# Tanh state-space scan, layer norms and a routed expert mixture

A Trainium2 kernel in raw Bass, and a series of changes to it. Each change is traced through the code, then its result is given.

The Tensor and Scalar engines run a tanh recurrence over many runs at once: each `scan_step` adds the drive and the `AT` product in `ps_scan`, and a tanh writes the state. If the ends of the runs do not match their seeds within `MET`, branches under `runs_met == 0` redo the scan in sequence. The tiles are then taken in groups of `T4 = 4`: while the expert products of group `g` run, the `piece` functions prepare group `g + 1` through the C product, two layer norms and the router logits. From group 1 on, the C product is made of three fp16 products of `states16` and `C16`, which carry scales that `c_un` takes off. The engines are separate programs, and semaphore counts such as `c_done`, `states_high`, `states_low` and `weights_ready` order every exchange between them.

## The inputs

The reference program's inputs, by name, type and shape:

~~~text
L0_attn_x: float32 [2, 2048, 256]
L0_attn_A: float32 [128, 128]
L0_attn_B: float32 [128, 256]
L0_attn_C: float32 [256, 128]
L0_attn_D: float32 [256]
L0_attn_gamma: float32 [256]
L0_attn_beta: float32 [256]
L0_ffn_router_weight: float32 [8, 256]
L0_ffn_correction_bias: float32 [8]
L0_ffn_w_gate: float32 [8, 256, 128]
L0_ffn_w_up: float32 [8, 256, 128]
L0_ffn_w_down: float32 [8, 128, 256]
L0_ffn_sw_gate: float32 [256, 128]
L0_ffn_sw_up: float32 [256, 128]
L0_ffn_sw_down: float32 [128, 256]
~~~

## The kernel

This version passes the check below. Parts that the changes do not touch are left out, as marked.

~~~python
from contextlib import ExitStack
import concourse.bass as bass
from concourse import mybir
ALU = mybir.AluOpType
ACT = mybir.ActivationFunctionType
F32 = mybir.dt.float32
F16 = mybir.dt.float16
I32 = mybir.dt.int32
AX_X = mybir.AxisListType.X
RMAX = bass.bass_isa.ReduceOp.max
P = 128
LN_EPS = 1e-5
MET = 2.0 ** -20
def ssm_moe_kernel(nc, x, A, B, C, D, gamma, beta, router_weight, correction_bias,
                   w_gate, w_up, w_down, sw_gate, sw_up, sw_down, comb_dram, out):
    NB, S, DM = x.shape
    NS = A.shape[0]
    E, _, I = w_gate.shape
    KT = DM // P
    L = NB * S // P
    NCH = P // NB
    WARM = 4
    T4 = 4
    G = L // T4
    GT = T4 * P
    E1 = E + 1
    EPG = E // 2
    assert NS == P and I == P and DM == 2 * P and L % (2 * T4) == 0
    XS = 2.0 ** 11
    WTOP = 14
    with ExitStack() as ctx:
        def sb(name, shape, dt=F32):
            return ctx.enter_context(nc.sbuf_tensor(name, shape, dt))
        def sem(name):
            return ctx.enter_context(nc.semaphore(name))
        xres = sb("xres", [P, L, DM])
        xskip = sb("xskip", [P, L, DM])
        xT = sb("xT", [P, KT, L, P])
        states = sb("states", [P, L, P])
        run_state = sb("run_state", [P, 2, P])
        seed = sb("seed", [P, NB, NCH])
# ... lines 42 to 51 left out
        AT = sb("AT", [P, NS])
        BT = sb("BT", [P, KT, NS])
        CT = sb("CT", [P, KT, P])
# ... lines 55 to 101 left out
        bank = [ctx.enter_context(nc.psum_tensor(f"bank{i}", [P, 512], F32)) for i in range(8)]
# ... lines 103 to 116 left out
        skip_done, res_done = sem("skip_done"), sem("res_done")
        wmax_part, wmax_known, wstep, weights_ready = sem("wmax_part"), sem("wmax_known"), sem("wstep"), sem("weights_ready")
        w_high = [sem(f"w_high{i}") for i in range(5)]
        def ahead_sems(prefix):
            names = ("c_done y1_done st1_done mv1_done scaled1 z1_done st2_done mv2_done x2_ready "
                     "rstd1_ready rstd2_ready x2_turned x2_high x2_low logits_done th_done choice_step route_step").split()
            return {name: sem(prefix + name) for name in names}
        main, again = ahead_sems(""), ahead_sems("again_")
        again_up, again_rstd_step = sem("again_up"), sem("again_rstd_step")
        states_high, states_low, rstd_step, rstd3_ready = sem("states_high"), sem("states_low"), sem("rstd_step"), sem("rstd3_ready")
        comb_turned, combT_ready, comb_written = sem("comb_turned"), sem("combT_ready"), sem("comb_written")
        comb_in = [sem(f"comb_in{e}") for e in range(E)]
        up_done, silu_done, gu_done, h_done, h_high, h_low, down_done = (
            sem("up_done"), sem("silu_done"), sem("gu_done"), sem("h_done"),
            sem("h_high"), sem("h_low"), sem("down_done"))
        last_down = sem("last_down")
        z2_done, st3_done, mv3_done, out_ready, out_sent = (
            sem("z2_done"), sem("st3_done"), sem("mv3_done"), sem("out_ready"), sem("out_sent"))
        x_dram = x.rearrange("b s d -> (b s) d").rearrange("(p l) d -> p l d", l=L)
        out_dram = out.rearrange("b s d -> (b s) d").rearrange("(p l) d -> p l d", l=L)
        chunks = [L // T4 - 1] + list(range(L // T4 - 1))
        pairs = [c * T4 // 2 + j for c in chunks for j in range(T4 // 2)]
        WEIGHT_LOADS = [
            (w_gate.rearrange("e (k p) i -> p (e k) i", p=P), wg[:, 1:E1, :, :].rearrange("p e k i -> p (e k) i"),
             sw_gate.rearrange("(k p) i -> p k i", p=P), wg[:, 0, :, :]),
            (w_up.rearrange("e (k p) i -> p (e k) i", p=P), wu[:, 1:E1, :, :].rearrange("p e k i -> p (e k) i"),
             sw_up.rearrange("(k p) i -> p k i", p=P), wu[:, 0, :, :]),
            (w_down.rearrange("e i d -> i e d"), wd[:, 1:E1, :], sw_down, wd[:, 0, :])]
        NVEC = 3
        FIRST = 2
        HALVES = 2 * (len(pairs) - FIRST)
        PE_AT = {1: (0, 0), 2: (0, 1), 4: (1, 0), 5: (1, 1), 16: (4, 0), 17: (4, 1), 20: (5, 0), 21: (5, 1),
                 24: (6, 0), 25: (6, 1)}
        ACT_AT = {18: 5, 22: 6, 26: 7}
        UP_FROM = 26
        NUP = 2 * 3 * KT
        CHOICE_STEPS, STEPS = 10, 6
        block = ctx.enter_context(nc.Block())
        @block.sync
        def _(sp):
            def load_x(n):
                parts = [(0, 2, x_in[chunks[n]]), (2, 4, x_rest)] if n == 0 else [(0, 4, x_in[chunks[n]])]
                for t0, t1, arrived in parts:
                    part = slice(chunks[n] * T4 + t0, chunks[n] * T4 + t1)
                    sp.dma_start(xres[:, part, :], x_dram[:, part, :]).then_inc(arrived, 16)
            def load_weights(i):
                routed, to_routed, shared, to_shared = WEIGHT_LOADS[i]
                sp.dma_start(to_routed, routed).then_inc(w_in[i], 16)
                sp.dma_start(to_shared, shared).then_inc(w_in[i], 16)
            sp.dma_start(A_sb[:, :], A).then_inc(AB_in, 16)
            sp.dma_start(B_sb[:, :], B).then_inc(AB_in, 16)
            load_x(0)
            load_x(1)
            sp.dma_start(C_sb[:, :, :], C.rearrange("(k p) n -> p k n", p=P)).then_inc(Cr_in, 16)
            sp.dma_start(rw_sb[:, :], router_weight).then_inc(Cr_in, 16)
            sp.dma_start(D_bc[:, :], D.partition_broadcast(P)).then_inc(D_in, 16)
            load_x(2)
            load_weights(0)
            load_x(3)
# ... lines 176 to 184 left out
            def send(tile, count):
                sp.wait_ge(out_ready, tile + count)
                sp.dma_start(out_dram[:, bass.ds(tile, count), :], xskip[:, bass.ds(tile, count), :]).then_inc(out_sent, 16)
            def spread_comb(g):
                sp.wait_ge(combT_ready, g + 1)
                there = comb_dram[:, bass.ds(g * GT, GT)]
                sp.dma_start(there, combT[:, :]).then_inc(comb_written, 16)
                sp.wait_ge(comb_written, (g + 1) * 16)
                for e in range(E):
                    if not isinstance(g, int):
                        sp.wait_ge(h_done, (g - 1) * E + (e + 1))
                    sp.dma_start(comb_all[:, e, :], comb_dram[e, bass.ds(g * GT, GT)].partition_broadcast(P)
                                 ).then_inc(comb_in[e], 16)
# ... lines 198 to 205 left out
        def _(pe):
# ... lines 207 to 209 left out
            for k in range(KT):
                last = pe.transpose(ps_mats[0][:, (k + 1) * P:(k + 2) * P], B_sb[:, k * P:(k + 1) * P], ident[:, :])
            last.then_inc(AB_turned, 1)
            def turn_Cr():
                pe.wait_ge(Cr_in, 16 * 2)
                for k in range(KT):
                    pe.transpose(ps_mats[1][:, k * P:(k + 1) * P], C_sb[:, k, :], ident[:, :])
                for k in range(KT):
                    last = pe.transpose(ps_mats[1][:, KT * P + k * E:KT * P + (k + 1) * E], rw_sb[:, k * P:(k + 1) * P],
                                        ident[0:E, 0:E])
                last.then_inc(Cr_turned, 1)
            def turn_x(n, k):
                pair = pairs[n]
                pe.wait_ge(x_rest if n == 1 else x_in[pair * 2 // T4], 16)
                for j in range(2):
                    last = pe.transpose(ps_xT[(2 * n + k) % 4][:, j * P:(j + 1) * P],
                                        xres[:, pair * 2 + j, k * P:(k + 1) * P], ident[:, :])
                last.then_inc(xT_turned, 1)
            def drive(s, tile):
                if s % 2 == 0 and s < 2 * FIRST:
                    pe.wait_ge(xT_first, s + 2)
                elif s % 2 == 0 and s < L:
                    pe.wait_ge(xT_done, s - 2 * FIRST + 2)
                for k in range(KT):
                    pe.matmul(ps_scan[s % 2][:, 0:P], BT[:, k, :], xT[:, k, tile, :], start=(k == 0), stop=False)
            def scan_step(s, tiles, before):
                if s:
                    pe.wait_ge(scan_tanh, s)
                pe.matmul(ps_scan[s % 2][:, 0:P], AT[:, :], before, start=False, stop=True).then_inc(scan_mm, 1)
                if s + 1 < len(tiles):
                    drive(s + 1, tiles[s + 1])
            for n in range(FIRST):
                for k in range(KT):
                    turn_x(n, k)
            pe.wait_ge(AB_done, 1)
            pe.wait_ge(seed_clear, 2)
            seeds = seed[:, :, :].rearrange("p b c -> p (b c)")
            tiles = list(range(L - WARM, L)) + 2 * list(range(L))
            drive(0, tiles[0])
            for s in range(WARM + L):
                scan_step(s, tiles, seeds if s in (0, WARM) else run_state[:, (s - 1) % 2, :])
                if s < HALVES:
                    turn_x(FIRST + s // 2, s % 2)
                if s == WARM:
                    turn_Cr()
            def piece(e, g, par, sems, halves=(0, 1)):
                for half in halves:
                    if e in (0, 1):
                        if half == 0 and e == 1:
                            pe.wait_ge(sems["y1_done"], g * 2 + 1)
                        elif half == 0 and (not isinstance(g, int) or g):
                            pe.wait_ge(sems["th_done"], g)
                        elif half == 0:
                            pe.wait_ge(Cr_done, 2)
                        dst = ps_misc[:, half * DM:(half + 1) * DM]
                        t = 2 * e + half
                        if isinstance(g, int) and g == 0:
                            last = pe.matmul(dst, states[:, t, :], CT[:, :, :].rearrange("p k d -> p (k d)"),
                                             start=True, stop=True)
                        else:
                            pe.wait_ge(states_low, g)
                            for m, (ps, pc) in enumerate(((0, 0), (0, 1), (1, 0))):
                                last = pe.matmul(dst, states16[:, ps, t, :], C16[:, pc, :, :].rearrange("p k d -> p (k d)"),
                                                 start=(m == 0), stop=(m == 2))
                        last.then_inc(sems["c_done"], 1)
                    elif e in (4, 5):
                        if half == 0 and e == 4:
                            pe.wait_ge(sems["x2_ready"], g * T4 + 2)
                        elif half == 0:
                            pe.wait_ge(sems["x2_low"], g * 2 + 1)
                        for j in range(2):
                            pe.transpose(ps_misc[:, (half * 2 + j) * P:(half * 2 + j + 1) * P],
                                         x2[:, par, 2 * (e - 4) + j, half * P:(half + 1) * P],
                                         ident[:, :]).then_inc(sems["x2_turned"], 1)
                    elif e == 6:
                        if half == 0:
                            pe.wait_ge(sems["x2_low"], g * 2 + 2)
                        for t in (2 * half, 2 * half + 1):
                            n = 0
                            for px, pw in ((0, 0), (0, 1), (1, 0)):
                                for k in range(KT):
                                    last = pe.matmul(ps_misc[:, t * E:(t + 1) * E], x2T[:, par, px, k, t * P:(t + 1) * P],
                                                     rw16[:, pw, k, :], start=(n == 0), stop=(n == 3 * KT - 1))
                                    n += 1
                            last.then_inc(sems["logits_done"], 1)
            def up_products(e, par, b, of=range(NUP)):
                for n in of:
                    ps, w = ((ps_g[b], wg16), (ps_u[b], wu16))[n // (NUP // 2)]
                    m = n % (NUP // 2)
                    pw, px = ((0, 0), (0, 1), (1, 0))[m % 3]
                    last = pe.matmul(ps[:, :], w[:, pw, e, m // 3, :], x2T[:, par, px, m // 3, :],
                                     start=(m == 0), stop=(m == NUP // 2 - 1))
                return last
            def up(g, e, par, b):
                n = g * E1 + e
                if not isinstance(n, int) or n >= 2:
                    pe.wait_ge(gu_done, n - 1)
                if e == 0:
                    pe.wait_ge(main["x2_low"], g * 2 + 2)
                up_products(e, par, b).then_inc(up_done, 1)
            def early_up(n):
                last = up_products(n // NUP, 0, n // NUP, of=(n % NUP,))
                if n % NUP == NUP - 1:
                    last.then_inc(up_done, 1)
            n_up = 0
            for i in range(L):
                s = WARM + L + i
                scan_step(s, tiles, seeds if i == 0 else states[:, i - 1, :])
                if i in PE_AT:
                    e, half = PE_AT[i]
                    piece(e, 0, 0, main, halves=(half,))
                if i == UP_FROM:
                    pe.wait_ge(weights_ready, 4)
                if i >= UP_FROM:
                    for n in (n_up, n_up + 1):
                        early_up(n)
                    n_up += 2
            for n in range(n_up, 2 * NUP):
                early_up(n)
            pe.wait_ge(met_known, 1)
            runs_met = pe.value_load(met[0:1, 0:1], min_val=0, max_val=1)
            with pe.If(runs_met == 0):
                with pe.Fori(0, NCH) as c:
                    with pe.Fori(0, L // 2) as l:
                        for j in range(2):
                            for k in range(KT):
                                pe.matmul(ps_scan[j][:, 0:NB], BT[:, k, :],
                                                 xT[:, k, l * 2 + j, :].rearrange("p (b c) -> p c b", b=NB)[:, c, :],
                                                 start=(k == 0), stop=False)
                            pe.wait_ge(fb_tanh, c * L + l * 2 + (j + 1))
                            pe.matmul(ps_scan[j][:, 0:NB], AT[:, :], fb_state[:, 1 - j, :],
                                      start=False, stop=True).then_inc(fb_mm, 1)
                pe.wait_ge(fb_kept, NCH * L)
                for e in range(E1):
                    piece(e, 0, 0, again)
                for e in range(2):
                    up_products(e, 0, e).then_inc(again_up, 1)
                pe.wait_ge(again["route_step"], STEPS)
            def turn_comb(g):
                pe.wait_ge(main["route_step"], (g + 1) * STEPS)
                if not isinstance(g, int) or g:
                    pe.wait_ge(combT_ready, g)
                for t in range(T4):
                    last = pe.transpose(ps_comb[0:E, t * P:(t + 1) * P], comb[:, t, :], ident[:, :])
                last.then_inc(comb_turned, 1)
            def down_product(e, t, m, start=False):
                ph, pw = ((0, 0), (0, 1), (1, 0))[m]
                return pe.matmul(ps_y[t // 2][:, (t % 2) * DM:(t % 2 + 1) * DM],
                                 h16[:, e % 3, ph, t * P:(t + 1) * P], wd16[:, pw, e, :],
                                 start=start, stop=(e == E1 - 1 and m == 2), skip_group_check=True)
            def down(g, e):
                pe.wait_ge(h_low, g * E1 + (e + 1))
                if e == 0 and (not isinstance(g, int) or g):
                    pe.wait_ge(z2_done, 2 * g)
                for t in range(T4):
                    for m in range(3):
                        last = down_product(e, t, m, start=(e == 0 and t % 2 == 0 and m == 0))
                last.then_inc(down_done, 1)
            def group(g, par, first=False, final=False):
                for e in range(E1):
                    b = (par + e) % 2
                    if e < E1 - 1:
                        if e or not first:
                            up(g, e + 1, par, 1 - b)
                    elif not final:
                        up(g + 1, 0, 1 - par, 1 - b)
                        turn_comb(g + 1)
                    if e:
                        down(g, e - 1)
                    elif not first:
                        down(g - 1, E1 - 1)
                    if not final:
                        piece(e, g + 1, 1 - par, main)
            turn_comb(0)
            pe.wait_ge(weights_ready, 5)
            group(0, 0, first=True)
            group(1, 1)
            with pe.Fori(1, G // 2 - 1) as two:
                group(two * 2, 0)
                group(two * 2 + 1, 1)
            group(G - 2, 0)
            group(G - 1, 1, final=True)
            pe.wait_ge(h_high, G * E1)
            for t in range(T4):
                for m in range(2):
                    down_product(E1 - 1, t, m)
            pe.wait_ge(h_low, G * E1)
            for t in range(T4):
                down_product(E1 - 1, t, 2).then_inc(last_down, 1)
        @block.scalar
        def _(act):
            def piece(e, g, par, sems):
                if e in (5, 6):
                    half = e - 5
                    act.wait_ge(sems["x2_turned"], g * 8 + 4 * (half + 1))
                    nc.scalar.activation(
                        x2T[:, par, 0, :, half * 2 * P:(half + 1) * 2 * P],
                        ps_misc[:, :].rearrange("p (k t) -> p k t", k=KT), ACT.Copy, scale=XS).then_inc(sems["x2_high"], 1)
                elif e == 7:
                    act.wait_ge(sems["logits_done"], (g + 1) * T4)
                    if not isinstance(g, int) or g:
                        act.wait_ge(sems["choice_step"], g * CHOICE_STEPS)
                    nc.scalar.activation(th[:, :, :], ps_misc[:, 0:T4 * E].rearrange("p (t e) -> p t e", t=T4),
                                         ACT.Tanh, scale=l_un[:, 0:1]).then_inc(sems["th_done"], 1)
            act.wait_ge(seed_clear, 1)
            nc.scalar.activation(act_warm[:, :], seed[:, 0, 0:1], ACT.Silu)
            def step(s, dst):
                act.wait_ge(scan_mm, s + 1)
                nc.scalar.activation(dst, ps_scan[s % 2][:, 0:P], ACT.Tanh).then_inc(scan_tanh, 1)
            for s in range(WARM + L):
                if s in (WARM - 1, WARM + L - 1):
# ... lines 421 to 431 left out
            for i in range(L):
                step(WARM + L + i, states[:, i, :])
                if i in ACT_AT:
                    piece(ACT_AT[i], 0, 0, main)
            act.wait_ge(met_known, 1)
            runs_met = act.value_load(met[0:1, 0:1], min_val=0, max_val=1)
            with act.If(runs_met == 0):
                act.sem_inc(fb_tanh, 1)
                with act.Fori(0, NCH) as c:
                    with act.Fori(0, L // 2) as l:
                        for j in range(2):
                            act.wait_ge(fb_mm, c * L + l * 2 + (j + 1))
                            nc.scalar.activation(states[:, l * 2 + j, :].rearrange("p (b c) -> p c b", b=NB)[:, c, :],
                                                 ps_scan[j][:, 0:NB], ACT.Tanh).then_inc(fb_kept, 1)
                            nc.scalar.activation(fb_state[:, j, :], ps_scan[j][:, 0:NB], ACT.Tanh).then_inc(fb_tanh, 1)
# ... lines 447 to 449 left out
            def silu(g, e, b):
                n = g * E1 + e
                act.wait_ge(up_done, n + 1)
                if not isinstance(n, int) or n >= 2:
                    act.wait_ge(gu_done, n - 1)
                nc.scalar.activation(sg[:, b, :], ps_g[b][:, :], ACT.Silu, scale=g_un[:, 0:1]).then_inc(silu_done, 1)
            def high(g, e, b):
                n = g * E1 + e
                if e:
                    act.wait_ge(h_done, g * E + e)
                else:
                    act.wait_ge(gu_done, n + 1)
                if not isinstance(n, int) or n >= 3:
                    act.wait_ge(down_done, n - 2)
                nc.scalar.activation(h16[:, e % 3, 0, :], h[:, b, :], ACT.Copy).then_inc(h_high, 1)
            def copy_comb(g):
                act.wait_ge(comb_turned, g + 1)
                if not isinstance(g, int) or g:
                    act.wait_ge(comb_written, g * 16)
                nc.scalar.activation(combT[:, :], ps_comb[0:E, 0:GT], ACT.Copy).then_inc(combT_ready, 1)
            def group(g, par, first=False, final=False):
                for e in range(E1):
                    silu(g, e, (par + e) % 2)
                    if e == 0 and first:
                        copy_comb(0)
                    if e == 0 and not final:
                        act.wait_ge(main["c_done"], (g + 1) * T4)
                        nc.scalar.activation(states16[:, 0, :, :], states[:, bass.ds((g + 1) * T4, T4), :],
                                             ACT.Copy, scale=XS).then_inc(states_high, 1)
                    if e == 7 and not final:
                        piece(e, g + 1, 1 - par, main)
                    elif e == 8 and not final:
                        copy_comb(g + 1)
                    high(g, e, (par + e) % 2)
                    if e < 7 and not final:
                        piece(e, g + 1, 1 - par, main)
            group(0, 0, first=True)
            group(1, 1)
            with act.Fori(1, G // 2 - 1) as two:
                group(two * 2, 0)
                group(two * 2 + 1, 1)
            group(G - 2, 0)
            group(G - 1, 1, final=True)
        @block.vector
        def _(dve):
            nc.vector.memset(seed[:, :, :], 0.0).then_inc(seed_clear, 1)
            nc.vector.memset(fb_state[:, :, :], 0.0).then_inc(seed_clear, 1)
            dve.wait_ge(AB_turned, 1)
            nc.vector.tensor_copy(AT[:, :], ps_mats[0][:, 0:P])
            nc.vector.tensor_copy(BT[:, :, :].rearrange("p k n -> p (k n)"), ps_mats[0][:, P:(KT + 1) * P]).then_inc(AB_done, 1)
            UN = 2.0 ** -WTOP / XS
            HS = 2.0 ** 15 / (DM * DM * 4)
            WEIGHTS = [
# ... lines 503 to 505 left out
                (3, wd[:, :, :].rearrange("p e d -> p (e d)"), wd16[:, :, :, :].rearrange("p a e d -> p a (e d)")),
                (4, CT[:, :, :].rearrange("p k d -> p (k d)"), C16[:, :, :, :].rearrange("p a k d -> p a (k d)"))]
            def greatest(i):
                nc.vector.tensor_reduce(wmax[:, i:i + 1], WEIGHTS[i][1], AX_X, ALU.max,
                                        apply_absolute_value=True).then_inc(wmax_part, 1)
# ... lines 511 to 527 left out
            def split(i):
                _, flat, parts = WEIGHTS[i]
                nc.vector.tensor_scalar(parts[:, 0, :], flat, wscale[:, i:i + 1], None, ALU.mult).then_inc(w_high[i], 1)
                dve.wait_ge(w_high[i], 1)
                nc.vector.scalar_tensor_tensor(parts[:, 1, :], flat, wscale[:, i:i + 1], parts[:, 0, :],
                                               ALU.mult, ALU.subtract).then_inc(weights_ready, 1)
            for n in range(FIRST):
                for k in range(KT):
# ... lines 536 to 539 left out
            nc.vector.tensor_copy(rwT[:, :, :].rearrange("p k n -> p (k n)"),
                                  ps_mats[1][:, KT * P:KT * P + KT * E]).then_inc(Cr_done, 1)
            nc.vector.tensor_copy(CT[:, :, :].rearrange("p k n -> p (k n)"),
                                  ps_mats[1][:, 0:KT * P]).then_inc(Cr_done, 1)
            dve.wait_ge(Cr_done, 2)
            greatest(2)
            greatest(4)
            for i in (0, 1, 3):
                dve.wait_ge(w_in[min(i, 2)], 16 * 2)
                greatest(i)
            scales()
            for i in (0, 1, 3, 2):
                split(i)
            def stats(k, g, src, st_sem, mv_sem, t0, t1):
                for t in range(t0, t1):
                    nc.vector.bn_stats(st[:, k, t, :], src(t)).then_inc(st_sem, 1)
                dve.wait_ge(st_sem, g * T4 + t1)
                nc.vector.memset(carrier[:, :], 0.0)
                for t in range(t0, t1):
                    nc.vector.bn_aggr(mv[:, k, t, :], st[:, k, t, :]).then_inc(mv_sem, 1)
            def piece(e, g, par, sems):
                if e in (1, 2):
                    e -= 1
                    dve.wait_ge(sems["c_done"], g * T4 + 2 * (e + 1))
                    dst, sums = y1[:, 2 * e:2 * e + 2, :], ps_misc[:, :].rearrange("p (j d) -> p j d", j=2)
                    skip = xskip[:, bass.ds(g * T4 + 2 * e, 2), :]
                    if isinstance(g, int) and g == 0:
                        nc.vector.tensor_tensor(dst, sums, skip, ALU.add).then_inc(sems["y1_done"], 1)
                    else:
                        nc.vector.scalar_tensor_tensor(dst, sums, c_un[:, 0:1], skip, ALU.mult, ALU.add
                                                       ).then_inc(sems["y1_done"], 1)
                    dve.wait_ge(sems["y1_done"], g * 2 + (e + 1))
                    stats(0, g, lambda t: y1[:, t, :], sems["st1_done"], sems["mv1_done"], 2 * e, 2 * e + 2)
                    dve.wait_ge(sems["mv1_done"], g * T4 + 2 * (e + 1))
                    for t in (2 * e, 2 * e + 1):
                        nc.vector.scalar_tensor_tensor(y1[:, t, :], y1[:, t, :], mv[:, 0, t, 0:1], gamma_bc[:, :],
                                                       ALU.subtract, ALU.mult).then_inc(sems["scaled1"], 1)
                elif e == 3:
                    dve.wait_ge(sems["rstd1_ready"], g + 1)
                    for t in range(T4):
                        dve.wait_ge(sems["scaled1"], g * T4 + (t + 1))
                        nc.vector.scalar_tensor_tensor(y1[:, t, :], y1[:, t, :], rstd[:, 0, 1, t:t + 1],
                                                       xres[:, g * T4 + t, :], ALU.mult, ALU.add).then_inc(sems["z1_done"], 1)
                    dve.wait_ge(sems["z1_done"], (g + 1) * T4)
                    stats(1, g, lambda t: y1[:, t, :], sems["st2_done"], sems["mv2_done"], 0, T4)
                elif e == 4:
                    dve.wait_ge(sems["rstd2_ready"], g + 1)
                    dve.wait_ge(sems["mv2_done"], (g + 1) * T4)
                    for t in range(T4):
                        nc.vector.tensor_scalar(x2[:, par, t, :], y1[:, t, :], mv[:, 1, t, 0:1],
                                                rstd[:, 1, 1, t:t + 1], ALU.subtract, ALU.mult).then_inc(sems["x2_ready"], 1)
                elif e in (5, 6):
                    half = e - 5
                    dve.wait_ge(sems["x2_high"], g * 2 + half + 1)
                    nc.vector.scalar_tensor_tensor(
                        x2T[:, par, 1, :, half * 2 * P:(half + 1) * 2 * P],
                        ps_misc[:, :].rearrange("p (k t) -> p k t", k=KT), XS,
                        x2T[:, par, 0, :, half * 2 * P:(half + 1) * 2 * P], ALU.mult, ALU.subtract).then_inc(sems["x2_low"], 1)
# ... lines 598 to 600 left out
                def then(ins):
                    nonlocal done
                    done += 1
                    ins.then_inc(sems["choice_step"], 1)
                    dve.wait_ge(sems["choice_step"], g * CHOICE_STEPS + done)
# ... lines 606 to 627 left out
            def weigh(g, sems):
                done = 0
                def then(ins):
                    nonlocal done
                    done += 1
                    ins.then_inc(sems["route_step"], 1)
                    dve.wait_ge(sems["route_step"], g * STEPS + done)
# ... lines 635 to 639 left out
                then(nc.vector.reciprocal(total[:, :, 0], total[:, :, 1]))
                if not isinstance(g, int) or g:
                    dve.wait_ge(comb_turned, g)
                then(tt(comb[:, :, :], kept[:, :, :], total[:, :, 0:1].to_broadcast([P, T4, E]), ALU.mult))
                assert done == STEPS, done
            dve.wait_ge(res_done, 2)
            dve.wait_ge(weights_ready, 4)
            for e in range(E1):
                piece(e, 0, 0, main)
# ... lines 649 to 653 left out
            nc.vector.tensor_tensor(met_diff[:, :, :],
                                    states[:, L - 1, :].rearrange("p (b c) -> p b c", b=NB)[:, :, 0:NCH - 1],
                                    seed[:, :, 1:NCH], ALU.subtract).then_inc(met_step, 1)
            dve.wait_ge(met_step, 1)
            nc.vector.tensor_reduce(met_row[:, 0:1], met_diff[:, :, :].rearrange("p b c -> p (b c)"), AX_X, ALU.max,
                                    apply_absolute_value=True).then_inc(met_part, 1)
            dve.wait_ge(met_all, 1)
            nc.vector.tensor_scalar(met[:, :], met_row[:, 1:2], MET, None, ALU.is_le).then_inc(met_known, 1)
            dve.wait_ge(met_known, 1)
            runs_met = dve.value_load(met[0:1, 0:1], min_val=0, max_val=1)
# ... lines 664 to 668 left out
            def inner(g, e, b):
                n = g * E1 + e
                dve.wait_ge(silu_done, n + 1)
                if not isinstance(n, int) or n >= 2:
                    dve.wait_ge(h_low, n - 1)
                if e == 0:
                    nc.vector.scalar_tensor_tensor(h[:, b, :], ps_u[b][:, :], u_un[:, 0:1], sg[:, b, :],
                                                   ALU.mult, ALU.mult).then_inc(gu_done, 1)
                else:
                    nc.vector.scalar_tensor_tensor(gu[:, b, :], ps_u[b][:, :], u_un[:, 0:1], sg[:, b, :],
                                                   ALU.mult, ALU.mult).then_inc(gu_done, 1)
                    dve.wait_ge(gu_done, n + 1)
                    dve.wait_ge(comb_in[e - 1], (g + 1) * 16)
                    nc.vector.tensor_tensor(h[:, b, :], comb_all[:, e - 1, :], gu[:, b, :], ALU.mult).then_inc(h_done, 1)
            def close(step, g, par):
                if step == 0:
                    dve.wait_ge(down_done, (g + 1) * E1)
                    for j in range(2):
                        part = x2[:, par, 2 * j:2 * j + 2, :]
                        nc.vector.scalar_tensor_tensor(z2[:, 2 * j:2 * j + 2, :], ps_y[j][:, :].rearrange("p (j d) -> p j d", j=2), y_un[:, 0:1],
                                                       part, ALU.mult, ALU.add).then_inc(z2_done, 1)
                elif step == 1:
                    dve.wait_ge(z2_done, (g + 1) * 2)
                    stats(2, g, lambda t: z2[:, t, :], st3_done, mv3_done, 0, T4)
                else:
                    dve.wait_ge(rstd3_ready, g + 1)
                    dve.wait_ge(mv3_done, (g + 1) * T4)
                    for t in range(T4):
                        nc.vector.tensor_scalar(xskip[:, g * T4 + t, :], z2[:, t, :], mv[:, 2, t, 0:1],
                                                rstd[:, 2, 1, t:t + 1], ALU.subtract, ALU.mult).then_inc(out_ready, 1)
            def group(g, par, first=False, final=False):
                for e in range(E1):
                    if e == 1 and first:
                        piece(1, 1, 1, main)
                    inner(g, e, (par + e) % 2)
                    if e == 0 and not final:
                        dve.wait_ge(states_high, g + 1)
                        nc.vector.scalar_tensor_tensor(states16[:, 1, :, :], states[:, bass.ds((g + 1) * T4, T4), :], XS,
                                                       states16[:, 0, :, :], ALU.mult, ALU.subtract).then_inc(states_low, 1)
                    if e in (1, 5, 6) and not first:
                        close((1, 5, 6).index(e), g - 1, 1 - par)
                    if not final:
                        if e > 1 or not first:
                            piece(e, g + 1, 1 - par, main)
                        if e == 7:
                            choose(g + 1, main)
                            weigh(g + 1, main)
            dve.wait_ge(res_done, L // T4)
            group(0, 0, first=True)
            group(1, 1)
            with dve.Fori(1, G // 2 - 1) as two:
                group(two * 2, 0)
                group(two * 2 + 1, 1)
            group(G - 2, 0)
            group(G - 1, 1, final=True)
            g = G - 1
            for half in range(2):
                dve.wait_ge(last_down, 2 * (half + 1))
                part = x2[:, g % 2, 2 * half:2 * half + 2, :]
                nc.vector.scalar_tensor_tensor(z2[:, 2 * half:2 * half + 2, :], ps_y[half][:, :].rearrange("p (j d) -> p j d", j=2), y_un[:, 0:1],
# ... lines 729 to 737 left out
        def _(pool):
# ... lines 739 to 752 left out
            def skip(n):
                c = chunks[n]
                pool.wait_ge(x_in[c], 16)
                if n == 0:
                    pool.wait_ge(x_rest, 16)
                nc.gpsimd.tensor_tensor(xskip[:, c * T4:(c + 1) * T4, :], xres[:, c * T4:(c + 1) * T4, :],
                                        D_bc[:, :].unsqueeze(1).to_broadcast([P, T4, DM]), ALU.mult).then_inc(skip_done, 1)
            def residual(n):
                c = chunks[n]
                pool.wait_ge(skip_done, n + 1)
                pool.wait_ge(xT_turned, T4 * (n + 1))
                nc.gpsimd.tensor_tensor(xres[:, c * T4:(c + 1) * T4, :], xres[:, c * T4:(c + 1) * T4, :],
                                        beta_bc[:, :].unsqueeze(1).to_broadcast([P, T4, DM]), ALU.add).then_inc(res_done, 1)
# ... lines 766 to 773 left out
            def rsqrt(k, g, mv_sem, step_sem, ready, count, t0=0, t1=T4):
                pool.wait_ge(mv_sem, g * T4 + t1)
                nc.gpsimd.tensor_tensor(rstd[:, k, 0, t0:t1], mv[:, k, t0:t1, 1], eps[:, t0:t1], ALU.add).then_inc(step_sem, 1)
                pool.wait_ge(step_sem, count + 1)
                nc.gpsimd.tensor_tensor(rstd[:, k, 1, t0:t1], rstd[:, k, 0, t0:t1], neghalf[:, t0:t1], ALU.pow).then_inc(ready, 1)
# ... lines 779 to 789 left out
            def low(g, e, b):
                pool.wait_ge(h_high, g * E1 + (e + 1))
                nc.gpsimd.tensor_tensor(h16[:, e % 3, 1, :], h[:, b, :], h16[:, e % 3, 0, :], ALU.subtract).then_inc(h_low, 1)
            def group(g, par, first=False, final=False):
                count = g * 3 + (2 if first else 1)
                for e in range(E1):
                    low(g, e, (par + e) % 2)
                    if e == 2 and not final:
                        rsqrt(0, g + 1, main["mv1_done"], rstd_step, main["rstd1_ready"], count)
                    elif e == 3 and not final:
                        rsqrt(1, g + 1, main["mv2_done"], rstd_step, main["rstd2_ready"], count + 1)
                    elif e == 5 and not first:
                        rsqrt(2, g - 1, mv3_done, rstd_step, rstd3_ready, count + (0 if final else 2))
            group(0, 0, first=True)
            group(1, 1)
            with pool.Fori(1, G // 2 - 1) as two:
                group(two * 2, 0)
                group(two * 2 + 1, 1)
            group(G - 2, 0)
            group(G - 1, 1, final=True)
            for half in range(2):
                rsqrt(2, G - 1, mv3_done, rstd_step, rstd3_ready, (G - 1) * 3 + 2 + half, 2 * half, 2 * half + 2)
_INS = ["L0_attn_x", "L0_attn_A", "L0_attn_B", "L0_attn_C", "L0_attn_D", "L0_attn_gamma", "L0_attn_beta",
        "L0_ffn_router_weight", "L0_ffn_correction_bias", "L0_ffn_w_gate", "L0_ffn_w_up", "L0_ffn_w_down",
        "L0_ffn_sw_gate", "L0_ffn_sw_up", "L0_ffn_sw_down"]
def kernel(**inputs):
# ... lines 816 to 820 left out
    for name in _INS:
        a = np.ascontiguousarray(inputs[name])
        arrays[f"in_{name}_dram"] = a
        args.append(nc.dram_tensor(f"in_{name}_dram", a.shape, mybir.dt.from_np(a.dtype), kind="ExternalInput").ap())
    shape = inputs["L0_attn_x"].shape
    args.append(nc.dram_tensor("comb_dram", (*inputs["L0_ffn_router_weight"].shape[:1], shape[0] * shape[1]), F32,
                               kind="Internal").ap())
    args.append(nc.dram_tensor("out_0_dram", shape, F32, kind="ExternalOutput").ap())
# ... lines 829 to 832 left out
~~~

## The check

Each version is built for the chip and then run in the instruction-level simulator with its race detector on. The run must end, and the outputs must be finite and agree with the reference within bounds. A version can fail by a data race (a PSUM bank conflict among them), a semaphore race, a deadlock, NaN or inf, wrong values, a read of memory that it has not written, or a refusal by the build. The simulator fills memory that was never written with NaN and refuses most reads of bytes that still belong to an earlier tile.

## Change 1, to the kernel above

This one passes the check and is taken as given; some later changes start from it.

~~~diff
--- before.py
+++ after.py
@@ -319,7 +319,7 @@
                     e, half = PE_AT[i]
                     piece(e, 0, 0, main, halves=(half,))
                 if i == UP_FROM:
-                    pe.wait_ge(weights_ready, 4)
+                    pe.wait_ge(weights_ready, 5)
                 if i >= UP_FROM:
                     for n in (n_up, n_up + 1):
                         early_up(n)
~~~

## Change 2, to the kernel above

~~~diff
--- before.py
+++ after.py
@@ -149,6 +149,7 @@
                  24: (6, 0), 25: (6, 1)}
         ACT_AT = {18: 5, 22: 6, 26: 7}
         UP_FROM = 26
+        WHOLE = 2
         NUP = 2 * 3 * KT
         CHOICE_STEPS, STEPS = 10, 6
         block = ctx.enter_context(nc.Block())
@@ -472,7 +473,7 @@
                     silu(g, e, (par + e) % 2)
                     if e == 0 and first:
                         copy_comb(0)
-                    if e == 0 and not final:
+                    if e == 0 and not first and not final:
                         act.wait_ge(main["c_done"], (g + 1) * T4)
                         nc.scalar.activation(states16[:, 0, :, :], states[:, bass.ds((g + 1) * T4, T4), :],
                                              ACT.Copy, scale=XS).then_inc(states_high, 1)
@@ -563,7 +564,7 @@
                     dve.wait_ge(sems["c_done"], g * T4 + 2 * (e + 1))
                     dst, sums = y1[:, 2 * e:2 * e + 2, :], ps_misc[:, :].rearrange("p (j d) -> p j d", j=2)
                     skip = xskip[:, bass.ds(g * T4 + 2 * e, 2), :]
-                    if isinstance(g, int) and g == 0:
+                    if isinstance(g, int) and g < WHOLE:
                         nc.vector.tensor_tensor(dst, sums, skip, ALU.add).then_inc(sems["y1_done"], 1)
                     else:
                         nc.vector.scalar_tensor_tensor(dst, sums, c_un[:, 0:1], skip, ALU.mult, ALU.add
@@ -701,8 +702,8 @@
                     if e == 1 and first:
                         piece(1, 1, 1, main)
                     inner(g, e, (par + e) % 2)
-                    if e == 0 and not final:
-                        dve.wait_ge(states_high, g + 1)
+                    if e == 0 and not first and not final:
+                        dve.wait_ge(states_high, g + 2 - WHOLE)
                         nc.vector.scalar_tensor_tensor(states16[:, 1, :, :], states[:, bass.ds((g + 1) * T4, T4), :], XS,
                                                        states16[:, 0, :, :], ALU.mult, ALU.subtract).then_inc(states_low, 1)
                     if e in (1, 5, 6) and not first:
~~~

The Scalar and Vector engines no longer form `states16` for group 1, and the Vector `piece` adds that group's sums without `c_un`. Two things are to be checked: whether `states_low` reaches each count that the Tensor engine's `piece` waits for, and whether the products left in `ps_misc` for group 1 have the scale that the plain `tensor_tensor` add expects.

On the Scalar and Vector engines `if e == 0 and not first and not final:` skips group 0, so `states_high` and `states_low` get their first increments in `group(1, 1)`. The Tensor engine's `piece` is unchanged. At `e == 0` of `group(0, 0, first=True)` it runs for group 1, takes the else arm and meets `pe.wait_ge(states_low, g)` with `g` at 1 and the count at 0. `c_done` stands at the 4 of group 0.

The Vector engine finishes `inner` at `e == 0` and calls `piece(1, 1, 1, main)`, which waits for `c_done` at 1 * 4 + 2 = 6. Increments 5 and 6 lie behind the `states_low` wait, and `states_low` lies in the Vector engine's next group. `h_done` stays 0, so the Scalar engine's `high` at `e == 1` waits for 1; `h_high` stays 1, so GPSIMD's `low` waits for 2.

The scale is a second fault: group 1's sums would carry `XS` and the scale of `C16`, yet be added without `c_un`. The circle of waits closes before such a sum exists.

Verdict: it deadlocks.

Result: the version deadlocked.

~~~text
DeadlockException: Deadlock detected!
simulate(): machine quiescent with 62 timeline(s) still parked — deadlock:
  core 0 I-2857: parked on SemWait { wait: SyncWait { sync_type: semaphore, id: 202, ant_name: Some("h_done"), wait_mode: sem_ge_imm, wait_value: Some(1), wait_reg: None }, receive_overhead_ns: 8 }
  core 0 I-2859: parked on DeviceAcquire { device: Engine { engine: Activation, component: WAIT_STAGE }, role: OTHER, parts: DeviceParts { mask: 65535, mode: 0 } }
  core 0 I-3622: parked on SemWait { wait: SyncWait { sync_type: semaphore, id: 146, ant_name: Some("c_done"), wait_mode: sem_ge_imm, wait_value: Some(6), wait_reg: None }, receive_overhead_ns: 7 }
  core 0 I-3624: parked on DeviceAcquire { device: Engine { engine: DVE, component: WAIT_STAGE }, role: OTHER, parts: DeviceParts { mask: 65535, mode: 0 } }
[cut]
~~~

## Change 3, on top of change 1

~~~diff
--- before.py
+++ after.py
@@ -10,7 +10,7 @@
 RMAX = bass.bass_isa.ReduceOp.max
 P = 128
 LN_EPS = 1e-5
-MET = 2.0 ** -20
+MET = -1.0
 def ssm_moe_kernel(nc, x, A, B, C, D, gamma, beta, router_weight, correction_bias,
                    w_gate, w_up, w_down, sw_gate, sw_up, sw_down, comb_dram, out):
     NB, S, DM = x.shape
@@ -149,6 +149,7 @@
                  24: (6, 0), 25: (6, 1)}
         ACT_AT = {18: 5, 22: 6, 26: 7}
         UP_FROM = 26
+        WHOLE = 2
         NUP = 2 * 3 * KT
         CHOICE_STEPS, STEPS = 10, 6
         block = ctx.enter_context(nc.Block())
@@ -263,11 +264,11 @@
                             pe.wait_ge(Cr_done, 2)
                         dst = ps_misc[:, half * DM:(half + 1) * DM]
                         t = 2 * e + half
-                        if isinstance(g, int) and g == 0:
+                        if isinstance(g, int) and g < WHOLE:
                             last = pe.matmul(dst, states[:, t, :], CT[:, :, :].rearrange("p k d -> p (k d)"),
                                              start=True, stop=True)
                         else:
-                            pe.wait_ge(states_low, g)
+                            pe.wait_ge(states_low, g - WHOLE + 1)
                             for m, (ps, pc) in enumerate(((0, 0), (0, 1), (1, 0))):
                                 last = pe.matmul(dst, states16[:, ps, t, :], C16[:, pc, :, :].rearrange("p k d -> p (k d)"),
                                                  start=(m == 0), stop=(m == 2))
@@ -381,7 +382,6 @@
                     if not final:
                         piece(e, g + 1, 1 - par, main)
             turn_comb(0)
-            pe.wait_ge(weights_ready, 5)
             group(0, 0, first=True)
             group(1, 1)
             with pe.Fori(1, G // 2 - 1) as two:
@@ -472,7 +472,7 @@
                     silu(g, e, (par + e) % 2)
                     if e == 0 and first:
                         copy_comb(0)
-                    if e == 0 and not final:
+                    if e == 0 and not first and not final:
                         act.wait_ge(main["c_done"], (g + 1) * T4)
                         nc.scalar.activation(states16[:, 0, :, :], states[:, bass.ds((g + 1) * T4, T4), :],
                                              ACT.Copy, scale=XS).then_inc(states_high, 1)
@@ -563,7 +563,7 @@
                     dve.wait_ge(sems["c_done"], g * T4 + 2 * (e + 1))
                     dst, sums = y1[:, 2 * e:2 * e + 2, :], ps_misc[:, :].rearrange("p (j d) -> p j d", j=2)
                     skip = xskip[:, bass.ds(g * T4 + 2 * e, 2), :]
-                    if isinstance(g, int) and g == 0:
+                    if isinstance(g, int) and g < WHOLE:
                         nc.vector.tensor_tensor(dst, sums, skip, ALU.add).then_inc(sems["y1_done"], 1)
                     else:
                         nc.vector.scalar_tensor_tensor(dst, sums, c_un[:, 0:1], skip, ALU.mult, ALU.add
@@ -701,8 +701,8 @@
                     if e == 1 and first:
                         piece(1, 1, 1, main)
                     inner(g, e, (par + e) % 2)
-                    if e == 0 and not final:
-                        dve.wait_ge(states_high, g + 1)
+                    if e == 0 and not first and not final:
+                        dve.wait_ge(states_high, g + 2 - WHOLE)
                         nc.vector.scalar_tensor_tensor(states16[:, 1, :, :], states[:, bass.ds((g + 1) * T4, T4), :], XS,
                                                        states16[:, 0, :, :], ALU.mult, ALU.subtract).then_inc(states_low, 1)
                     if e in (1, 5, 6) and not first:
~~~

Group 1's C products are made from whole `states` and `CT` rather than the split halves, the `weights_ready` wait before `group(0, 0, first=True)` goes, and `MET` becomes -1.0. Two things are to be checked: whether the `states[:, t, :]` operand names group 1's own tiles when `g` is 1, and whether the shifted `states_high` and `states_low` counts agree across the three engines.

The Tensor engine's `piece` sets `t = 2 * e + half`, with `e` in (0, 1), so `t` runs from 0 to 3 whatever the group. With `g < WHOLE` the whole product is now taken for `g` at 1 as well, and its operand is `states[:, t, :]`: tiles 0 to 3, which are group 0's. Group 1's tiles are 4 to 7. The Vector `piece` adds `xskip[:, bass.ds(g * T4 + 2 * e, 2), :]`, which for `g` at 1 does name tiles 4 to 7. The branches that `MET = -1.0` selects write `states[:, l * 2 + j, :]` and keep the same tile numbering.

The counts agree. In group `g`, from 1 to the last but one, the Scalar engine raises `states_high` to `g`, the Vector engine waits for `g + 2 - WHOLE`, which is `g`, and raises `states_low` to `g`. The Tensor engine's wait for group `g + 1` is `g + 1 - WHOLE + 1`, again `g`. The wait for 5 at `UP_FROM` still covers `C16`.

Every engine thus goes on, and group 1's rows are built from group 0's states with group 1's skip term: finite, but wrong.

Verdict: it gives wrong values.

Result: the version gave wrong values.

~~~text
output 0 (2, 2048, 256): relative error 6.225e-02 (under 2e-2 is asked for); farthest at (1, 1190, 139): -3.010955572128296 for -1.9219623804092407
~~~

## Change 4, to the kernel above

~~~diff
--- before.py
+++ after.py
@@ -381,7 +381,6 @@
                     if not final:
                         piece(e, g + 1, 1 - par, main)
             turn_comb(0)
-            pe.wait_ge(weights_ready, 5)
             group(0, 0, first=True)
             group(1, 1)
             with pe.Fori(1, G // 2 - 1) as two:
~~~

The Tensor engine's wait for `weights_ready` to reach 5, ahead of `group(0, 0, first=True)`, is removed. Two things are to be checked: whether some other wait orders the `split` that writes `C16` before the Tensor engine's `piece` first reads `C16`, and whether the wait for 4 at `UP_FROM` covers the `split` of `wd16` that `down_product` reads.

`C16` is read in the else arm of the Tensor engine's `piece`, first for group 1 in `group(0, 0, first=True)`, behind `pe.wait_ge(states_low, g)` with `g` at 1. The Vector engine makes that increment after its `inner` at `e == 0`, and its next step is `piece(1, 1, 1, main)`, which waits for `c_done` at 6. In the kernel above the Tensor engine asks for the fifth `weights_ready` before it makes `c_done` 5 and 6, so the split of `C16` must precede that wait in the Vector stream. Neither `inner` nor the lines from there to the wait hold a split, so it precedes `inner` too.

The Trainium skill's PSUM page says that the VectorE queue is strict FIFO and that an update attached to an engine instruction fires on its completion, and the Vector op that raises `states_low` is issued after the split of `C16`. `states_low` at 1 therefore covers `C16`.

`for i in (0, 1, 3, 2):` splits index 3, `wd` into `wd16`, third of four. Each call raises `weights_ready` once, so the wait for 4 at `UP_FROM`, earlier in the Tensor program than any `down_product`, covers `wd16`.

Verdict: it passes the check.

Result: the version passed the check.

## Change 5, on top of change 1

~~~diff
--- before.py
+++ after.py
@@ -149,6 +149,7 @@
                  24: (6, 0), 25: (6, 1)}
         ACT_AT = {18: 5, 22: 6, 26: 7}
         UP_FROM = 26
+        WHOLE = 2
         NUP = 2 * 3 * KT
         CHOICE_STEPS, STEPS = 10, 6
         block = ctx.enter_context(nc.Block())
@@ -263,11 +264,11 @@
                             pe.wait_ge(Cr_done, 2)
                         dst = ps_misc[:, half * DM:(half + 1) * DM]
                         t = 2 * e + half
-                        if isinstance(g, int) and g == 0:
-                            last = pe.matmul(dst, states[:, t, :], CT[:, :, :].rearrange("p k d -> p (k d)"),
+                        if isinstance(g, int) and g < WHOLE:
+                            last = pe.matmul(dst, states[:, g * T4 + t, :], CT[:, :, :].rearrange("p k d -> p (k d)"),
                                              start=True, stop=True)
                         else:
-                            pe.wait_ge(states_low, g)
+                            pe.wait_ge(states_low, g - WHOLE + 1)
                             for m, (ps, pc) in enumerate(((0, 0), (0, 1), (1, 0))):
                                 last = pe.matmul(dst, states16[:, ps, t, :], C16[:, pc, :, :].rearrange("p k d -> p (k d)"),
                                                  start=(m == 0), stop=(m == 2))
@@ -381,7 +382,6 @@
                     if not final:
                         piece(e, g + 1, 1 - par, main)
             turn_comb(0)
-            pe.wait_ge(weights_ready, 5)
             group(0, 0, first=True)
             group(1, 1)
             with pe.Fori(1, G // 2 - 1) as two:
@@ -472,7 +472,7 @@
                     silu(g, e, (par + e) % 2)
                     if e == 0 and first:
                         copy_comb(0)
-                    if e == 0 and not final:
+                    if e == 0 and not first and not final:
                         act.wait_ge(main["c_done"], (g + 1) * T4)
                         nc.scalar.activation(states16[:, 0, :, :], states[:, bass.ds((g + 1) * T4, T4), :],
                                              ACT.Copy, scale=XS).then_inc(states_high, 1)
@@ -563,7 +563,7 @@
                     dve.wait_ge(sems["c_done"], g * T4 + 2 * (e + 1))
                     dst, sums = y1[:, 2 * e:2 * e + 2, :], ps_misc[:, :].rearrange("p (j d) -> p j d", j=2)
                     skip = xskip[:, bass.ds(g * T4 + 2 * e, 2), :]
-                    if isinstance(g, int) and g == 0:
+                    if isinstance(g, int) and g < WHOLE:
                         nc.vector.tensor_tensor(dst, sums, skip, ALU.add).then_inc(sems["y1_done"], 1)
                     else:
                         nc.vector.scalar_tensor_tensor(dst, sums, c_un[:, 0:1], skip, ALU.mult, ALU.add
@@ -701,8 +701,8 @@
                     if e == 1 and first:
                         piece(1, 1, 1, main)
                     inner(g, e, (par + e) % 2)
-                    if e == 0 and not final:
-                        dve.wait_ge(states_high, g + 1)
+                    if e == 0 and not first and not final:
+                        dve.wait_ge(states_high, g + 2 - WHOLE)
                         nc.vector.scalar_tensor_tensor(states16[:, 1, :, :], states[:, bass.ds((g + 1) * T4, T4), :], XS,
                                                        states16[:, 0, :, :], ALU.mult, ALU.subtract).then_inc(states_low, 1)
                     if e in (1, 5, 6) and not first:
~~~

Group 1's C products are made from whole `states` and `CT`, the split form starts at group 2, and the later `weights_ready` wait is removed. Two things are to be checked: whether the `states_high` and `states_low` counts, now starting one group later, still order every write and read of `states16`, and whether group 1's tiles and scale in `ps_misc` match what the Vector `piece` adds.

With `WHOLE = 2` the split form starts in `group(1, 1)`. In group `g` the Scalar engine waits for `c_done` at `(g + 1) * T4`, writes `states16[:, 0, :, :]` for group `g + 1` and raises `states_high` to `g`. The Vector engine waits for `g + 2 - WHOLE`, which is `g`, writes part 1 and raises `states_low` to `g`. The Tensor engine's wait for group `g + 1` is `g + 1 - WHOLE + 1`, also `g`. The `c_done` count covers all products through group `g`, so no part is overwritten while it is still read. `C16` is covered by the wait for 5 at `UP_FROM`, which stands earlier in the same Tensor program.

For `g` at 1, `states[:, g * T4 + t, :]` with `t` from 0 to 3 names tiles 4 to 7, and the `scan_step` after each has waited for its tanh; if the scan is redone, the wait for `fb_kept` at `NCH * L` covers them. `states` and `CT` carry no scale. The Vector `piece` takes the plain add with `xskip` tiles 4 to 7.

At group 2 the integer fails `g < WHOLE` on both engines, and loop values fail `isinstance`, so scaled sums always meet `c_un`.

Verdict: it passes the check.

Result: the version passed the check.

## Change 6, on top of change 5

~~~diff
--- before.py
+++ after.py
@@ -10,7 +10,7 @@
 RMAX = bass.bass_isa.ReduceOp.max
 P = 128
 LN_EPS = 1e-5
-MET = 2.0 ** -20
+MET = -1.0
 def ssm_moe_kernel(nc, x, A, B, C, D, gamma, beta, router_weight, correction_bias,
                    w_gate, w_up, w_down, sw_gate, sw_up, sw_down, comb_dram, out):
     NB, S, DM = x.shape
@@ -382,6 +382,7 @@
                     if not final:
                         piece(e, g + 1, 1 - par, main)
             turn_comb(0)
+            pe.wait_ge(weights_ready, 5)
             group(0, 0, first=True)
             group(1, 1)
             with pe.Fori(1, G // 2 - 1) as two:
@@ -563,7 +564,7 @@
                     dve.wait_ge(sems["c_done"], g * T4 + 2 * (e + 1))
                     dst, sums = y1[:, 2 * e:2 * e + 2, :], ps_misc[:, :].rearrange("p (j d) -> p j d", j=2)
                     skip = xskip[:, bass.ds(g * T4 + 2 * e, 2), :]
-                    if isinstance(g, int) and g < WHOLE:
+                    if isinstance(g, int) and g == 0:
                         nc.vector.tensor_tensor(dst, sums, skip, ALU.add).then_inc(sems["y1_done"], 1)
                     else:
                         nc.vector.scalar_tensor_tensor(dst, sums, c_un[:, 0:1], skip, ALU.mult, ALU.add
~~~

`MET` becomes -1.0, the `weights_ready` wait before `group(0, 0, first=True)` returns, and the Vector `piece` takes the plain add for group 0 only. Two things are to be checked: whether the `c_un` factor applied to group 1 matches the scale of the products that the Tensor engine leaves in `ps_misc`, and whether the `runs_met == 0` branches complete with matching semaphore counts on all engines.

For `g` at 1 the Tensor engine's `piece` satisfies `g < WHOLE` and multiplies `states[:, g * T4 + t, :]` by `CT`. Neither operand is scaled, so `ps_misc` holds the C product itself. The Vector `piece` now tests `g == 0`, so group 1 goes to `scalar_tensor_tensor` with `c_un[:, 0:1]`. That same column serves groups 2 onward, whose sums carry `XS = 2.0 ** 11` from `states16` and a column of `wscale` from `C16`; it takes both off. Applied to group 1 it removes scales that were never put on, and the C term is lost almost wholly beside `xskip`.

`MET = -1.0` makes `ALU.is_le` on a greatest absolute value false, so the branches run. The Scalar engine opens with `act.sem_inc(fb_tanh, 1)` and adds one per step; the Tensor engine's step `k`, from 0, waits for `k + 1`, and `fb_mm` is awaited at `k + 1` too. `fb_kept` reaches `NCH * L`. These pieces use group 0, which is unscaled on both sides.

The returned wait for 5 repeats the one at `UP_FROM`. What is left is group 1's rows normalised from a sum with almost none of its C term, which are wrong values.

Verdict: it gives wrong values.

Result: the version gave wrong values.

~~~text
output 0 (2, 2048, 256): relative error 4.583e-02 (under 2e-2 is asked for); farthest at (0, 68, 212): 1.4341710805892944 for 0.44876235723495483
~~~

## Change 7, on top of change 5

~~~diff
--- before.py
+++ after.py
@@ -10,7 +10,7 @@
 RMAX = bass.bass_isa.ReduceOp.max
 P = 128
 LN_EPS = 1e-5
-MET = 2.0 ** -20
+MET = -1.0
 def ssm_moe_kernel(nc, x, A, B, C, D, gamma, beta, router_weight, correction_bias,
                    w_gate, w_up, w_down, sw_gate, sw_up, sw_down, comb_dram, out):
     NB, S, DM = x.shape
@@ -264,11 +264,11 @@
                             pe.wait_ge(Cr_done, 2)
                         dst = ps_misc[:, half * DM:(half + 1) * DM]
                         t = 2 * e + half
-                        if isinstance(g, int) and g < WHOLE:
-                            last = pe.matmul(dst, states[:, g * T4 + t, :], CT[:, :, :].rearrange("p k d -> p (k d)"),
+                        if isinstance(g, int) and g == 0:
+                            last = pe.matmul(dst, states[:, t, :], CT[:, :, :].rearrange("p k d -> p (k d)"),
                                              start=True, stop=True)
                         else:
-                            pe.wait_ge(states_low, g - WHOLE + 1)
+                            pe.wait_ge(states_low, g)
                             for m, (ps, pc) in enumerate(((0, 0), (0, 1), (1, 0))):
                                 last = pe.matmul(dst, states16[:, ps, t, :], C16[:, pc, :, :].rearrange("p k d -> p (k d)"),
                                                  start=(m == 0), stop=(m == 2))
~~~

`MET` becomes -1.0, and the Tensor engine's `piece` makes whole products for group 0 only, taking `states16` and waiting for `states_low` at `g` from group 1 on. Two things are to be checked: whether `states_low` reaches each of those counts given where the Scalar and Vector groups form `states16`, and whether the Vector `piece` expects the scale of group 1's products in `ps_misc`.

`states_low` is raised by the Vector engine only under `if e == 0 and not first and not final:`, so its first increment comes in `group(1, 1)`. The Scalar engine's `states_high` has the same condition. The Tensor engine's `piece` now sends group 1 to the else arm, and in `group(0, 0, first=True)` at `e == 0` it stops at `pe.wait_ge(states_low, g)` with `g` at 1 and the count at 0. The `runs_met == 0` branch before it calls `piece` for group 0 alone and raises no `states_low`.

The Vector engine passes `inner` at `e == 0`, then enters `piece(1, 1, 1, main)` and waits for `c_done` at 1 * 4 + 2 = 6. The count is 4, and the next two increments lie behind the Tensor engine's wait. `inner` at `e == 1` is not reached, so `h_done` stays 0 and the Scalar engine's `high` waits for 1; `h_high` stays 1 and GPSIMD's `low` waits for 2. No engine can move.

The scale is a second fault: the Vector `piece` still adds group 1 plainly, while its sums would be scaled ones. The stop comes before any such sum is made.

Verdict: it deadlocks.

Result: the version deadlocked.

~~~text
DeadlockException: Deadlock detected!
simulate(): machine quiescent with 62 timeline(s) still parked — deadlock:
  core 0 I-2856: parked on SemWait { wait: SyncWait { sync_type: semaphore, id: 202, ant_name: Some("h_done"), wait_mode: sem_ge_imm, wait_value: Some(1), wait_reg: None }, receive_overhead_ns: 8 }
  core 0 I-2858: parked on DeviceAcquire { device: Engine { engine: Activation, component: WAIT_STAGE }, role: OTHER, parts: DeviceParts { mask: 65535, mode: 0 } }
  core 0 I-3621: parked on SemWait { wait: SyncWait { sync_type: semaphore, id: 146, ant_name: Some("c_done"), wait_mode: sem_ge_imm, wait_value: Some(6), wait_reg: None }, receive_overhead_ns: 7 }
  core 0 I-3623: parked on DeviceAcquire { device: Engine { engine: DVE, component: WAIT_STAGE }, role: OTHER, parts: DeviceParts { mask: 65535, mode: 0 } }
[cut]
~~~

## Change 8, on top of change 5

~~~diff
--- before.py
+++ after.py
@@ -265,7 +265,7 @@
                         dst = ps_misc[:, half * DM:(half + 1) * DM]
                         t = 2 * e + half
                         if isinstance(g, int) and g < WHOLE:
-                            last = pe.matmul(dst, states[:, g * T4 + t, :], CT[:, :, :].rearrange("p k d -> p (k d)"),
+                            last = pe.matmul(dst, states[:, t, :], CT[:, :, :].rearrange("p k d -> p (k d)"),
                                              start=True, stop=True)
                         else:
                             pe.wait_ge(states_low, g - WHOLE + 1)
~~~

The whole C product in the Tensor engine's `piece` now takes its stationary operand from `states[:, t, :]` instead of `states[:, g * T4 + t, :]`. Two things are to be checked: whether the tiles of `states` read when `g` is 1 are those of group 1, and whether the sums in `ps_misc` belong to the same tiles as the `xskip` slice that the Vector `piece` adds.

In the Tensor engine's `piece`, `t = 2 * e + half` with `e` in (0, 1) and `half` in (0, 1), so `t` takes the values 0 to 3 and holds nothing of the group. For `g` at 0 the two forms `t` and `g * T4 + t` are the same number. For `g` at 1, which `g < WHOLE` also lets into this arm, `states[:, t, :]` names tiles 0 to 3, while group 1 consists of tiles 4 to 7. The operand is group 0's states a second time.

The sums go to `ps_misc[:, half * DM:(half + 1) * DM]`, and the Vector `piece` adds `xskip[:, bass.ds(g * T4 + 2 * e, 2), :]`. With `g` at 1 that slice is tiles 4 and 5, then 6 and 7. Each sum therefore joins the C product of tile `t` with the skip term of tile `4 + t`.

Tiles 0 to 3 were written by the scan long before, and no wait or increment moves, so every engine runs on with finite data. Group 1's rows then pass through the layer norms, router and experts from the wrong states, and the output differs from the reference there.

Verdict: it gives wrong values.

Result: the version gave wrong values.

~~~text
output 0 (2, 2048, 256): relative error 6.225e-02 (under 2e-2 is asked for); farthest at (1, 1190, 139): -3.0109550952911377 for -1.9219623804092407
~~~
